# A change to a kernel

A Trainium2 kernel in raw Bass. Each change is traced through the code before it is run; then its result is given, and at the end why.

## The inputs

From the reference program:

~~~python
kernel_name = 'mk_decoder_postln_d1_seqx_r8_3b9038'
~~~

The reference program's inputs, by name, type and shape:

~~~text
x: float32 [4, 256, 256]
itok_BxS_13_99985: int32 [4, 256]
ctx_2048: float32 [4, 256, 256]
L0_attn_Wq: float32 [64, 256]
L0_attn_Wk: float32 [64, 256]
L0_attn_Wv: float32 [256, 256]
L0_attn_Wo: float32 [256, 256]
L0_ffn_Wr: float32 [256, 4]
L0_ffn_br: float32 [4]
L0_ffn_Wg: float32 [4, 256, 1024]
L0_ffn_Wu: float32 [4, 256, 1024]
L0_ffn_Wd: float32 [4, 1024, 256]
~~~

## The kernel

This version passes the check below. Parts that the changes do not touch are left out, as marked.

~~~python
from contextlib import ExitStack
import numpy as np
import concourse.bass as bass
from concourse import mybir
ALU = mybir.AluOpType
ACT = mybir.ActivationFunctionType
AX = mybir.AxisListType
F32 = mybir.dt.float32
F32R = mybir.dt.float32r
BF16 = mybir.dt.bfloat16
I32 = mybir.dt.int32
P = 128
D = 256
DK = D // P
BATCH, SEQ = 4, 256
TOKENS = BATCH * SEQ
CHUNKS = TOKENS // P
RANK = 64
E = 4
# ... lines 20 to 24 left out
T = (TOKENS + E * (P - 1)) // P
EPS = 1e-5
FAR = float(1 << 20)
LOG, TOK, ROW = D, D + E, 264
XL = D + E
QKW = DK * 2 * RANK
REGION = TOKENS
BLOCKS2 = E * (REGION // P) + 1
PIECE = 512
GU = DK * 2 * FQ
CHUNK = GU + (FQ // P) * D
SLOTS = 3
CW = E + D + E
EARLY = 3
# ... lines 39 to 46 stand in the diff
    scr1 = nc.dram_tensor("x1_sorted", (T * P, ROW), F32).ap()
    scr2 = nc.dram_tensor("x2_sorted", (BLOCKS2 * P, ROW), F32).ap()
    with ExitStack() as ctx:
        def sb(name, shape, dt=F32):
            return ctx.enter_context(nc.sbuf_tensor(name, shape, dt))
        def sem(name):
            return ctx.enter_context(nc.semaphore(name))
# ... lines 54 to 59 left out
        rows = sb("rows", [P, T, ROW])
        buf = sb("buf", [P, T, ROW])
# ... lines 62 to 65 left out
        br_all = sb("br_all", [P, E])
        logit = sb("logit", [P, T, E])
        nmr = sb("nmr", [P, 2])
        mv2 = sb("mv2", [P, T, 2])
        ve2 = sb("ve2", [P, T])
        nm2 = sb("nm2", [P, T])
        rstd2 = sb("rstd2", [P, T])
        nmr2 = sb("nmr2", [P, T])
        padrow = sb("padrow", [P, ROW])
        ident = sb("ident", [P, P])
        below = sb("below", [P, P], BF16)
        ones = sb("ones", [P, P], BF16)
# ... lines 78 to 82 left out
        begins = sb("begins", [P, E, CHUNKS])
# ... lines 84 to 88 left out
        prio = sb("prio", [P, E])
        mhalf = sb("mhalf", [P, T])
        idf = sb("idf", [P, CHUNKS])
        ge1 = sb("ge1", [P, E + 1, CHUNKS])
        m1 = sb("m1", [P, CHUNKS, E], BF16)
        m1cum = sb("m1cum", [P, CHUNKS + 1, E], BF16)
        pos1 = sb("pos1", [P, CHUNKS, E])
# ... lines 96 to 109 stand in the diff
        count3 = sb("count3", [P, 3, BLOCKS])
        slot_of = sb("slot_of", [P, BLOCKS])
        shift = sb("shift", [P, BLOCKS + 1])
        step_of = sb("step_of", [P, BLOCKS])
# ... lines 114 to 123 left out
        stats = sb("stats", [P, 2, 6])
        mv = sb("mv", [P, 2, 2, 2])
        rstd = sb("rstd", [P, 2, 2])
        lmax = sb("lmax", [P, T])
        lw = sb("lw", [P, T, E + 1])
        lwmax = sb("lwmax", [P, T])
# ... lines 130 to 151 left out
        CTXN, CTX = E * DK * D, E * DK * CW
        phase2 = w_hi[:, HALF + CTXN:HALF + CTXN + CTX + 4 * D].bitcast(F32)
        ctx_f = phase2[:, 0:CTX]
        ctx4 = ctx_f.rearrange("p (e k n) -> p e k n", e=E, k=DK)
# ... lines 156 to 158 left out
        def x2s(t, part):
            o = t * 2 * D + part * D
            return xr[:, o:o + D]
        bank = [ctx.enter_context(nc.psum_tensor(f"bank{i}", [P, 512], F32)) for i in range(8)]
# ... lines 163 to 169 stand in the diff
        d_aqk, d_avo, d_xT0, d_xT, d_x, d_ids, d_wr = (
            sem(n) for n in ("d_aqk", "d_avo", "d_xT0", "d_xT", "d_x", "d_ids", "d_wr"))
        d_init1, d_init2 = sem("d_init1"), sem("d_init2")
        d_chunk = [sem(f"d_chunk{i}") for i in range(SLOTS)]
        d_rows = [sem(f"d_rows{t}") for t in range(T)]
        d_scat1, d_scat2, d_out = [sem(f"d_scat1_{i}") for i in range(2)], [sem(f"d_scat2_{i}") for i in range(2)], sem("d_out")
        d_ctx = sem("d_ctx")
        consts = sem("consts")
        pad_ready = sem("pad_ready")
        wvo_done, wvo_copied = sem("wvo_done"), sem("wvo_copied")
        m1_ready, r1_done, route1 = sem("m1_ready"), sem("r1_done"), sem("route1")
        qk_done, z_done, s_done, t_done, o_done = (sem(n) for n in ("qk_done", "z_done", "s_done", "t_done", "o_done"))
        qk_copied, z_copied, exp_done, aT_copied = (sem(n) for n in ("qk_copied", "z_copied", "exp_done", "aT_copied"))
        negmax_ready, o_read = sem("negmax_ready"), sem("o_read")
        var_ready, rstd_ready, row_ready = sem("var_ready"), sem("rstd_ready"), sem("row_ready")
        split_hi, split_lo = sem("split_hi"), sem("split_lo")
        dve_step = sem("dve_step")
        x_done, xhi_done, xlo_done, g_done = (sem(n) for n in ("x_done", "xhi_done", "xlo_done", "g_done"))
        silu_done, h_done, ht_done, hhi_done, hlo_done = (
            sem(n) for n in ("silu_done", "h_done", "ht_done", "hhi_done", "hlo_done"))
        y_done, y_read = sem("y_done"), sem("y_read")
        d_ctxn = sem("d_ctxn")
        br_done, wrc_ready, m_done, router = (
            sem(n) for n in ("br_done", "wrc_ready", "m_done", "router"))
# ... lines 194 to 200 stand in the diff
        lexp_done, topw_ready = sem("lexp_done"), sem("topw_ready")
        out_ready = sem("out_ready")
        LN1, LN3 = 0, CHUNKS
        PIECES = CHUNK // PIECE
# ... lines 205 to 209 left out
                q, e = divmod(n, E)
                o = ((q % 2) * E + e) * CHUNK + i * PIECE
                got.append((stage[:, n % SLOTS, i * PIECE:(i + 1) * PIECE], w_hi[:, o:o + PIECE], w_lo[:, o:o + PIECE]))
            return got
# ... lines 214 to 227 stand in the diff
        def _(sp):
            xT_rows = xT_in.rearrange("p (k n) -> p k n", k=DK)
            def load_chunk(n):
                if n >= SLOTS:
                    sp.wait_ge(split_lo, pieces_to(n - SLOTS + 1))
                sp.dma_start(stage[:, n % SLOTS, :], wffn_in[n]).then_inc(d_chunk[n % SLOTS], 16)
            sp.dma_start(awt[:, 0:QKW], aw[:, 0:QKW]).then_inc(d_aqk, 16)
            sp.dma_start(xT[:, :, 0:SEQ], xT_rows[:, :, 0:SEQ]).then_inc(d_xT0, 16)
            sp.dma_start(awt[:, QKW:], aw[:, QKW:]).then_inc(d_avo, 16)
            sp.dma_start(xT[:, :, SEQ:], xT_rows[:, :, SEQ:]).then_inc(d_xT, 16)
# ... lines 238 to 250 stand in the diff
            for t in range(EARLY):
                sorted_rows(t)
# ... lines 253 to 258 stand in the diff
                return sp.value_load(row2[0:1, t:t + 1], min_val=0, max_val=(BLOCKS2 - 1) * P)
            def routed_row(t, r):
                sp.dma_start(rows[:, t, :], scr2[bass.ds(r, P), :]).then_inc(d_rows[t], 16)
            sp.wait_ge(row_table, 1)
            r = [first_row(t) for t in range(EARLY)]
            sp.wait_ge(d_scat2[0], 16 * ROUTED)
            for t in range(EARLY):
                routed_row(t, r[t])
            sp.wait_ge(row_table, 2)
            r = {t: first_row(t) for t in range(EARLY, EARLY + 2)}
            sp.wait_ge(d_scat2[1], 16 * (T - ROUTED))
            for t in range(EARLY, T):
# ... lines 271 to 275 left out
            sp.wait_ge(d_out, 16 * T)
        @block.gpsimd
        def _(pool):
            def const(ins):
                ins.then_inc(consts, 1)
                const.n += 1
# ... lines 282 to 288 left out
            const(g.memset(ones_f[:], 1.0))
            const(g.memset(ones32[:], 1.0))
            const(g.memset(shift[:, 0:1], 0.0))
            const(g.memset(mhalf[:], -0.5))
            const(g.memset(lw[:], 0.5))
            const(g.memset(buf[:, :, LOG:ROW], 0.0))
            const(g.iota(tile_no[:], pattern=[[1, T]], base=0, channel_multiplier=0,
                         allow_small_or_imprecise_dtypes=True))
            const(g.iota(tile_no1[:], pattern=[[1, T]], base=1, channel_multiplier=0,
                         allow_small_or_imprecise_dtypes=True))
            const(g.iota(begins[:], pattern=[[REGION, E], [P, CHUNKS]], base=0, channel_multiplier=0,
                         allow_small_or_imprecise_dtypes=True))
            const(g.iota(ends[:], pattern=[[REGION, E], [P, CHUNKS]], base=P, channel_multiplier=0,
                         allow_small_or_imprecise_dtypes=True))
            const(g.iota(expert_of[:].rearrange("p (e c) -> p e c", e=E), pattern=[[1, E], [0, CHUNKS]], base=0,
                         channel_multiplier=0, allow_small_or_imprecise_dtypes=True))
            const(g.iota(expert_from[:], pattern=[[CHUNKS, E - 1]], base=CHUNKS, channel_multiplier=0,
# ... lines 306 to 313 stand in the diff
                                  pattern=[[-1, P]], channel_multiplier=1))
            const(g.affine_select(out=below[:], in_=below[:], compare_op=ALU.is_gt, fill=0.0, base=0,
                                  pattern=[[1, P]], channel_multiplier=-1))
            const(g.iota(buf[:, 0:CHUNKS, TOK], pattern=[[P, CHUNKS]], base=0, channel_multiplier=1,
                         allow_small_or_imprecise_dtypes=True))
            assert const.n == CONSTS
            def split(k):
                _, _, src, hi, lo = all_pieces[k]
                pool.wait_ge(split_hi, k + 1)
                g.tensor_tensor(out=lo, in0=src, in1=hi.bitcast(F32), op=ALU.subtract).then_inc(split_lo, 1)
            def root(n, buf, i):
                pool.wait_ge(var_ready, n + 1)
                g.tensor_tensor(out=rstd[:, buf, i:i + 1], in0=mv[:, buf, i, 1:2], in1=mhalf[:, 0:1],
                                op=ALU.pow).then_inc(rstd_ready, 1)
            def scatter1(c):
                pool.wait_ge(row_ready, c + 1)
                g.indirect_dma_start(out=scr1, out_offset=bass.IndirectOffsetOnAxis(ap=slot1[:, c:c + 1], axis=0),
                                     in_=buf[:, c, :], in_offset=None, bounds_check=T * P - 1,
                                     oob_is_err=False).then_inc(d_scat1[c // (2 * SORTED)], 16)
            done = 0
            for _ in range(POOL_SPLITS[0]):
# ... lines 335 to 337 left out
            pool.wait_ge(d_init1, 16)
            for b in range(BATCH):
                for i in range(2):
                    root(LN1 + 2 * b + i, b % 2, i)
                for i in range(2):
                    scatter1(2 * b + i)
                for _ in range(POOL_SPLITS[b + 1]):
# ... lines 345 to 350 stand in the diff
                g.tensor_scalar(out=ve2[:, a:b], in0=mv2[:, a:b, 1], scalar1=EPS, scalar2=None,
                                op0=ALU.add).then_inc(pool_step, 1)
# ... lines 353 to 358 stand in the diff
                pool.wait_ge(nm2_ready, n + 1)
                g.tensor_tensor(out=nmr2[:, a:b], in0=nm2[:, a:b], in1=rstd2[:, a:b],
                                op=ALU.mult).then_inc(nmr2_ready, 1)
            def scatter2(t):
                pool.wait_ge(slot_ready, GROUP_OF[t] + 1)
                pool.wait_ge(x2_ready, t + 1)
# ... lines 365 to 383 stand in the diff
                    if q < NQ - 1:
                        for k in quarter_pieces(q + 1, t):
                            split(k)
            root(LN3, 0, 0)
            for t in range(T):
# ... lines 389 to 391 left out
                g.indirect_dma_start(out=out, out_offset=bass.IndirectOffsetOnAxis(ap=outidx[:, t:t + 1], axis=0),
                                     in_=buf[:, t, 0:D], in_offset=None, bounds_check=TOKENS - 1,
                                     oob_is_err=False).then_inc(d_out, 16)
        @block.tensor
        def _(pe):
            mm, tr = nc.tensor.matmul, nc.tensor.transpose
            def split_mm(dst, xhi, xlo, whi, wlo, start, stop):
# ... lines 399 to 404 stand in the diff
                for k in range(DK):
# ... lines 406 to 411 stand in the diff
            pe.wait_ge(d_avo, 16)
            for d in range(DK):
                for k in range(DK):
                    last = mm(pW[:, d * D:(d + 1) * D], wv[:, k, d * P:(d + 1) * P], woT[:, k, :],
                              start=k == 0, stop=k == DK - 1)
            last.then_inc(wvo_done, 1)
            pe.wait_ge(consts, CONSTS)
            pe.wait_ge(m1_ready, CHUNKS)
            R1 = pR1[:, 0:CHUNKS * E]
            mm(R1, below[:], m1[:].rearrange("p c e -> p (c e)"), start=True, stop=False)
            mm(R1, ones[:], m1cum[:, 0:CHUNKS, :].rearrange("p c e -> p (c e)"), start=False, stop=True)
            mm(pR1[:, 64:64 + E], ones[:], m1cum[:, CHUNKS, :], start=True, stop=True)
            mm(pR1[:, 72:72 + E], ones[:], m1cum[:, 2 * SORTED, :], start=True, stop=True).then_inc(r1_done, 1)
            pe.wait_ge(d_wr, 32)
            for k in range(DK):
                mm(pWrSum, ones_f[:], wr[:, k, :], start=k == 0, stop=k == DK - 1)
            mm(pBr, one_row[:], br[:], start=True, stop=True).then_inc(br_done, 1)
            def ctx_router():
# ... lines 430 to 432 left out
                for e in range(E):
                    for f in range(DK):
                        o = (e * DK + f) * E
                        for k in range(DK):
                            last = mm(pM[:, o:o + E], ctxn[:, e, k, f * P:(f + 1) * P], wrc[:, k, :],
                                      start=k == 0, stop=k == DK - 1)
                last.then_inc(m_done, 1)
            def z_of(b):
# ... lines 441 to 443 left out
                for i in range(2):
                    for k in range(DK):
                        o = b * SEQ + i * P
                        last = mm(pZ[:, i * D:(i + 1) * D], xT[:, k, o:o + P], wvo[:, k, :],
                                  start=k == 0, stop=k == DK - 1)
                last.then_inc(z_done, 1)
            def scores(b):
# ... lines 451 to 453 left out
                for i in range(2):
                    last = mm(pS[b % 2][:, i * SEQ:(i + 1) * SEQ], qk[:, b % 2, 0, i * P:(i + 1) * P],
                              qk[:, b % 2, 1, :], start=True, stop=True)
                last.then_inc(s_done, 1)
            def turn(b):
# ... lines 459 to 461 left out
                for j in range(2):
                    for i in range(2):
                        last = tr(pT[:, j * SEQ + i * P:j * SEQ + (i + 1) * P],
                                  at[:, b % 2, i, j * P:(j + 1) * P], ident[:])
                last.then_inc(t_done, 1)
            def mix(b):
# ... lines 468 to 470 left out
                for i in range(2):
                    if b >= 1:
                        pe.wait_ge(o_read, 2 * (b - 1) + i + 1)
                    for j in range(2):
                        last = mm(pO[i][:, 0:D], aT[:, b % 2, j, i * P:(i + 1) * P],
                                  zt[:, b % 2, j, :], start=j == 0, stop=j == 1)
                    last.then_inc(o_done, 1)
# ... lines 478 to 496 left out
            def tx(t):
                pe.wait_ge(d_rows[t], 16)
                if t >= 2:
                    pe.wait_ge(x1_copied, t - 1)
                for k in range(DK):
                    last = tr(pX[t % 2][:, k * P:(k + 1) * P], rows[:, t, k * P:(k + 1) * P], ident[:])
                last.then_inc(x_done, 1)
            def up(t):
                off = ctx_off(t)
# ... lines 506 to 508 left out
                for k in range(DK):
                    last = mm(pG[t % 2][:, 0:E + D], x1T[t % 2][:, k * P:(k + 1) * P], ctx_f[:, bass.ds(off + k * CW, E + D)],
                              start=k == 0, stop=k == DK - 1)
                last.then_inc(g_done, 1)
            def th(t):
                pe.wait_ge(h_done, t + 1)
                if t >= 1:
                    pe.wait_ge(h1_copied, t)
                for k in range(DK):
# ... lines 518 to 530 stand in the diff
                pe.wait_ge(mask_ready, n + 1)
# ... lines 532 to 538 stand in the diff
            pe.wait_ge(router, 2)
            pe.wait_ge(tables, 1)
# ... lines 541 to 546 stand in the diff
                    th(i - 1)
                    down(i - 2)
                    tx(i)
                    tx(i + 1)
                    up(i)
                else:
                    if i + 1 < T and i + 1 != EARLY:
# ... lines 554 to 569 stand in the diff
                    pe.wait_ge(xlo_done, t - 1)
                for k in range(DK):
                    last = tr(fX[t % 2][:, k * P:(k + 1) * P], rows[:, t, k * P:(k + 1) * P], ident[:])
                last.then_inc(x_done, 1)
# ... lines 574 to 577 left out
            def fup(j):
                q, t = items[j]
                off = w_off(j)
                if t == 0:
                    pe.wait_ge(split_lo, (q + 1) * Q_PIECES)
                if q == 0:
                    pe.wait_ge(xlo_done, t + 1)
                if j >= 2:
                    pe.wait_ge(h_done, T + j - 1)
                for k in range(DK):
                    w = bass.ds(off + ((q % 2) * E * CHUNK + k * 2 * FQ), 2 * FQ)
                    last = split_mm(fA[j % 2][:, :], x2s(t, 0)[:, k * P:(k + 1) * P], x2s(t, 1)[:, k * P:(k + 1) * P],
                                    w_hi[:, w], w_lo[:, w], k == 0, k == DK - 1)
                last.then_inc(g_done, 1)
            def fth(j):
# ... lines 593 to 595 left out
                for k in range(FQ // P):
                    last = tr(fH[j % 2][:, k * P:(k + 1) * P], hid[:, (T + j) % 2, k * P:(k + 1) * P], ident[:])
                last.then_inc(ht_done, 1)
            def fdown(j):
                q, t = items[j]
                pe.wait_ge(hlo_done, j + 1)
                if j >= 2:
                    pe.wait_ge(y_read, T + j - 1)
                b = j % 2
                off = offs.pop(j)
                for k in range(FQ // P):
                    w = bass.ds(off + ((q % 2) * E * CHUNK + GU + k * D), D)
                    last = split_mm(fY[j % 2][:, 0:D], hT[:, b, 0, k * P:(k + 1) * P], hT[:, b, 1, k * P:(k + 1) * P],
                                    w_hi[:, w], w_lo[:, w], k == 0, k == FQ // P - 1)
                last.then_inc(y_done, 1)
# ... lines 611 to 630 left out
        def _(act):
# ... lines 632 to 635 left out
            def copy_qk(b):
# ... lines 637 to 639 left out
                for w in range(2):
                    a(qk[:, b % 2, w, :], pQK[w * RANK:(w + 1) * RANK, 0:SEQ], ACT.Copy).then_inc(qk_copied, 1)
            def copy_z(b):
# ... lines 643 to 645 left out
                a(zt[:, b % 2, :, :].rearrange("p c d -> p (c d)"), pZ[:, :], ACT.Copy).then_inc(z_copied, 1)
# ... lines 647 to 653 left out
            def split(k):
                n, _, src, hi, _ = all_pieces[k]
                act.wait_ge(d_chunk[n % SLOTS], 16 * (n // SLOTS + 1))
                if n >= E:
                    act.wait_ge(y_done, T + (n // E - 1) * T)
                a(hi, src, ACT.Copy).then_inc(split_hi, 1)
            act.wait_ge(consts, CONSTS)
# ... lines 661 to 673 left out
            for b in range(BATCH):
# ... lines 675 to 677 left out
                a(aT[:, b % 2, :, :].rearrange("p j i -> p (j i)"), pT[:, :], ACT.Copy).then_inc(aT_copied, 1)
                if b + 1 < BATCH:
                    exps(b + 1)
                if b + 2 < BATCH:
                    copy_qk(b + 2)
# ... lines 683 to 692 stand in the diff
            a(ctx4[:, :, :, 0:E], wrc[:].unsqueeze(1).broadcast_to([P, E, DK, E]), ACT.Copy).then_inc(router, 1)
            act.wait_ge(m_done, 1)
            a(ctx4[:, :, :, E + D:CW], pM.rearrange("p (e k n) -> p e k n", e=E, k=DK), ACT.Copy).then_inc(router, 1)
            def x1copy(t):
# ... lines 697 to 699 left out
                a(x1T[t % 2], pX[t % 2][:, 0:D], ACT.Copy).then_inc(x1_copied, 1)
            def silu(t):
# ... lines 702 to 704 left out
                a(rows[:, t, LOG:LOG + E], pG[t % 2][:, 0:E], ACT.Copy)
                a(gate[:, t % 2, :], pG[t % 2][:, E:E + D], ACT.Silu).then_inc(silu_done, 1)
            def h1copy(t):
                act.wait_ge(ht_done, t + 1)
                if t >= 2:
# ... lines 710 to 719 stand in the diff
                    h1copy(i - 1)
                    x1copy(i)
                    x1copy(i + 1)
                    silu(i)
                else:
                    if i + 1 < T and i + 1 != EARLY:
                        x1copy(i + 1)
                    if i < T:
                        silu(i)
                    if 1 <= i:
# ... lines 730 to 737 stand in the diff
            def fsilu(j):
                act.wait_ge(g_done, T + j + 1)
                act.wait_ge(h_done, T + j - 1)
                a(gate[:, (T + j) % 2, :], fA[j % 2][:, 0:FQ], ACT.Silu).then_inc(silu_done, 1)
            def fhhi(j):
                act.wait_ge(ht_done, T + j + 1)
                act.wait_ge(y_done, T + j - 1)
                a(hT[:, j % 2, 0, :], fH[j % 2][:, 0:FQ], ACT.Copy).then_inc(hhi_done, 1)
            def norm_row(t):
                act.wait_ge(nmr_ready, t + 1)
                a(buf[:, t, 0:D], buf[:, t, 0:D], ACT.Identity, bias=nmr[:, t % 2:t % 2 + 1],
                  scale=rstd[:, t % 2, 0:1]).then_inc(out_ready, 1)
            fxhi(0)
            for i in range(len(items) + 4):
                if i == EARLY:
# ... lines 753 to 771 left out
                if i == T:
                    a(lexp[:], rows[:, :, LOG:LOG + E], ACT.Exp).then_inc(lexp_done, 1)
        @block.vector
        def _(dve):
            v = nc.vector
            steps = [0]
            def step(ins):
                steps[0] += 1
                ins.then_inc(dve_step, 1)
                dve.wait_ge(dve_step, steps[0])
            def per_block(counts):
                return counts.unsqueeze(2).broadcast_to([P, E, CHUNKS])
            def by_expert(row):
                return row.rearrange("p (e c) -> p e c", e=E)
# ... lines 786 to 788 left out
            def early_flags(counts):
                step(v.tensor_tensor(out=by_expert(whole[:]), in0=per_block(counts), in1=ends[:], op=ALU.is_ge))
                running(nth[:], whole[:])
# ... lines 792 to 816 left out
            def maxes(b):
                dve.wait_ge(s_done, b + 1)
                v.tensor_reduce(out=negmax[:, b % 2, :], in_=pS[b % 2][:, :].rearrange("p (i j) -> p i j", i=2),
                                axis=AX.X, op=ALU.max, negate=True).then_inc(negmax_ready, 1)
# ... lines 821 to 853 left out
            v.tensor_tensor(out=slot1[:], in0=key1[:], in1=moved[:], op=ALU.add).then_inc(route1, 1)
# ... lines 855 to 860 left out
            def row_moments(b, i):
                c = 2 * b + i
                row = buf[:, c, 0:D]
                dve.wait_ge(o_done, c + 1)
                v.scalar_tensor_tensor(out=row, in0=pO[i][:, 0:D], scalar=rinv[:, b % 2, i:i + 1],
                                       in1=row, op0=ALU.mult, op1=ALU.add).then_inc(o_read, 1)
# ... lines 867 to 870 left out
            def row_norm(b, i):
                dve.wait_ge(rstd_ready, LN1 + 2 * b + i + 1)
                row = buf[:, 2 * b + i, 0:D]
                v.scalar_tensor_tensor(out=row, in0=row, scalar=mv[:, b % 2, i, 0:1],
                                       in1=rstd[:, b % 2, i:i + 1].broadcast_to([P, D]),
                                       op0=ALU.subtract, op1=ALU.mult).then_inc(row_ready, 1)
# ... lines 877 to 885 left out
            def hidden(t):
                dve.wait_ge(silu_done, t + 1)
                if t >= 2:
                    dve.wait_ge(ht_done, t - 1)
# ... lines 890 to 900 stand in the diff
            def choose(n):
# ... lines 902 to 947 stand in the diff
                                     in1=tile_no[:, 0:w].unsqueeze(2).broadcast_to([P, w, BLOCKS]), op=ALU.is_le))
                step(v.tensor_reduce(out=block_no[:, a:b], in_=is_slot[:, a:b, :], axis=AX.X, op=ALU.add))
                v.scalar_tensor_tensor(out=row2[:, a:b], in0=block_no[:, a:b], scalar=float(P), in1=ones_f[:, 0:w],
                                       op0=ALU.mult, op1=ALU.mult).then_inc(row_table, 1)
                step(v.tensor_tensor(out=past[:, a:b, :], in0=block_no[:, a:b].unsqueeze(2).broadcast_to([P, w, E - 1]),
                                     in1=expert_from[:].unsqueeze(1).broadcast_to([P, w, E - 1]), op=ALU.is_ge))
                step(v.tensor_reduce(out=expert[:, a:b], in_=past[:, a:b, :], axis=AX.X, op=ALU.add))
                v.scalar_tensor_tensor(out=off2[:, a:b], in0=expert[:, a:b], scalar=float(CHUNK), in1=ones_f[:, 0:w],
# ... lines 956 to 999 stand in the diff
                v.tensor_tensor(out=hid[:, (T + j) % 2, :], in0=fA[j % 2][:, FQ:2 * FQ], in1=gate[:, (T + j) % 2, :],
                                op=ALU.mult).then_inc(h_done, 1)
            def fhlo(j):
                dve.wait_ge(hhi_done, j + 1)
                v.tensor_tensor(out=hT[:, j % 2, 1, :], in0=fH[j % 2][:, 0:FQ],
                                in1=hT[:, j % 2, 0, :].bitcast(F32), op=ALU.subtract).then_inc(hlo_done, 1)
            def fsum(j):
                q, t = items[j]
                dve.wait_ge(y_done, T + j + 1)
                if q == 0:
                    v.tensor_copy(acc[:, t, :], fY[j % 2][:, 0:D]).then_inc(y_read, 1)
                elif q < NQ - 1:
                    v.tensor_tensor(out=acc[:, t, :], in0=fY[j % 2][:, 0:D], in1=acc[:, t, :],
                                    op=ALU.add).then_inc(y_read, 1)
                if q == NQ - 2:
                    dve.wait_ge(y_read, T + j + 1)
                    step(v.scalar_tensor_tensor(out=acc[:, t, :], in0=acc[:, t, :], scalar=topw[:, t:t + 1],
                                                in1=rows[:, t, 0:D], op0=ALU.mult, op1=ALU.add))
            def gates():
                dve.wait_ge(lexp_done, 1)
                step(v.reduce_sum(lsum[:], lexp[:], AX.X))
                step(v.reciprocal(topw[:], lsum[:]))
                step(v.tensor_copy(outidx[:], rows[:, :, TOK]))
            def finish(t):
                dve.wait_ge(y_done, T + len(items) - T + t + 1)
                r = buf[:, t, 0:D]
                v.scalar_tensor_tensor(out=r, in0=fY[(len(items) - T + t) % 2][:, 0:D], scalar=topw[:, t:t + 1],
                                       in1=acc[:, t, :], op0=ALU.mult, op1=ALU.add).then_inc(y_read, 1)
                dve.wait_ge(y_read, len(items) + t + 1)
                step(v.bn_stats(stats[:, t % 2, :], r))
                step(v.bn_aggr(mv[:, t % 2, 0, :], stats[:, t % 2, :]))
                variance_eps(t % 2, 0).then_inc(var_ready, 1)
            def finish_norm(t):
                dve.wait_ge(rstd_ready, LN3 + t + 1)
                if t >= 2:
# ... lines 1035 to 1041 stand in the diff
                    fxlo(i)
# ... lines 1043 to 1049 stand in the diff
                    if 1 <= i <= len(items):
                        fhlo(i - 1)
                if 2 <= i <= len(items) + 1 - T:
                    fsum(i - 2)
# ... lines 1054 to 1095 left out
~~~

## The check

Each version is built for the chip and then run in the instruction-level simulator with its race detector on. The run must end, and the outputs must be finite and agree with the reference within bounds. A version can fail by a data race, a semaphore race, a deadlock, NaN or inf, wrong values, a read of memory that it has not written, or a refusal by the build. The simulator fills memory that was never written with NaN and refuses most reads of bytes that still belong to an earlier tile. The race detector takes semaphore waits and drains, with what follows from them, as order. Queue order serves between TensorE's matmuls and transposes, except in the row-tile case below; on another engine it does not order a compute instruction's write after an earlier compute instruction's read, whatever the distance. It also counts as data races, when nothing orders them, two engines on one PSUM bank and 32-partition quadrant, reads included; two matmuls from different row tiles of one tiling mode into one bank and quadrant; and two Pool instructions in which different Q7 cores both read or both write the same 16 partitions, the cores being counted from each operand's start partition. A wait on an engine's compute instruction covers its earlier compute instructions. Most reads of SBUF or PSUM bytes last written under another tensor's name are refused, padding included.

## Change 1, to the kernel above

~~~diff
--- before.py
+++ after.py
@@ -39,8 +39,10 @@
 LATE = T - EARLY
 SORTED = BATCH - 1
 ROUTED = 7
+WHOLE1 = -(-(TOKENS - E * (P - 1)) // P)
 BLOCKS = E * CHUNKS
-GROUPS = [(0, 4), (4, 7), (7, 9), (9, 11)]
+GROUPS = [(0, 3), (3, 5), (5, 7), (7, 9), (9, 11)]
+ADDED_BY_PE = (T - 2, T - 1)
 GROUP_OF = {t: n for n, (a, b) in enumerate(GROUPS) for t in range(a, b)}
 GROUP_ENDING = {b - 1: n for n, (a, b) in enumerate(GROUPS)}
 def route_kernel(nc, aw, xT_in, x_in, ids_in, wr_in, br_in, ctx_in, ctxn_in, wffn_in, out):
@@ -96,14 +98,13 @@
         key1 = sb("key1", [P, CHUNKS])
         moved = sb("moved", [P, CHUNKS])
         slot1 = sb("slot1", [P, CHUNKS], I32)
-        m2 = sb("m2", [P, T, E], BF16)
-        base8 = sb("base8", [P, T + 2, E], BF16)
+        m2 = sb("m2", [P, T, E + 1], BF16)
+        base8 = sb("base8", [P, T + 2, E + 1], BF16)
         prio2 = sb("prio2", [P, T, E])
-        pos2 = sb("pos2", [P, T, E])
-        slot2f = sb("slot2f", [P, T])
+        pos2 = sb("pos2", [P, T, E + 1])
         slot2 = sb("slot2", [P, T], I32)
         valid = sb("valid", [P, T])
-        far = sb("far", [P, T])
+        nrs2 = sb("nrs2", [P, T])
         whole = sb("whole", [P, BLOCKS])
         nth = sb("nth", [P, BLOCKS])
         flags = sb("flags", [P, 3, BLOCKS])
@@ -163,7 +164,7 @@
         pQK, pZ, pS, pT, pR1, pW = bank[0], bank[1], bank[2:4], bank[4], bank[6], bank[7]
         pO = [bank[5], bank[7]]
         pX, pG, pH, pY = [bank[0], bank[7]], [bank[1], bank[5]], bank[2], [bank[3], bank[4]]
-        pR = bank[6][:, 0:(T + 2) * E].rearrange("p (t e) -> p t e", e=E)
+        pR = bank[6][:, 0:(T + 2) * (E + 1)].rearrange("p (t e) -> p t e", e=E + 1)
         pWrSum, pBr, pM = bank[5][:, 0:E], bank[5][:, 8:8 + E], pR1[:, 160:160 + E * DK * E]
         fX = [bank[0], bank[7]]
         fA, fH, fY = [bank[1], bank[5]], [bank[2], bank[6]], [bank[3], bank[4]]
@@ -194,7 +195,9 @@
         aggr_ready, x1_copied, h1_copied = sem("aggr_ready"), sem("x1_copied"), sem("h1_copied")
         aggr2_ready, rstd2_ready, nmr2_ready, nm2_ready = (
             sem(n) for n in ("aggr2_ready", "rstd2_ready", "nmr2_ready", "nm2_ready"))
-        pool_step, lw_half = sem("pool_step"), sem("lw_half")
+        pool_step, valid_step, valid_ready = sem("pool_step"), sem("valid_step"), sem("valid_ready")
+        y_evicted = sem("y_evicted")
+        nrs_ready, shift2_ready = sem("nrs_ready"), sem("shift2_ready")
         x2_ready, nmr_ready = sem("x2_ready"), sem("nmr_ready")
         mask_ready, r_done, slot_ready = (sem(n) for n in ("mask_ready", "r_done", "slot_ready"))
         tables, row_table = sem("tables"), sem("row_table")
@@ -214,14 +217,14 @@
         all_pieces = [(n, i) + p for n in range(NQ * E) for i, p in enumerate(piece_list(n))]
         Q_PIECES = E * PIECES
         ACT_SPLITS = [2, 1, 3, 2, 2, 2]
-        POOL_SPLITS = [4, 1, 1, 1, 5]
+        POOL_SPLITS = [4, 0, 0, 0, 8]
         assert sum(ACT_SPLITS) == sum(POOL_SPLITS) == Q_PIECES
         share = [0, 1, 1, 2, 1, 2, 1, 2, 1, 1, 0]
         assert sum(share) == Q_PIECES and len(share) == T
         def quarter_pieces(q, t):
             a = q * Q_PIECES + sum(share[:t])
             return range(a, a + share[t])
-        CONSTS = 22
+        CONSTS = 23
         items = [(q, t) for q in range(NQ) for t in range(T)]
         block = ctx.enter_context(nc.Block())
         @block.sync
@@ -238,13 +241,16 @@
             load_chunk(0)
             sp.dma_start(buf[:, 0:CHUNKS, 0:D], x_in.rearrange("p (c d) -> p c d", c=CHUNKS)).then_inc(d_x, 16)
             sp.wait_ge(pad_ready, 1)
-            sp.dma_start(scr1.rearrange("(p r) c -> p r c", p=P),
-                         padrow[:].unsqueeze(1).broadcast_to([P, T, ROW])).then_inc(d_init1, 16)
+            sp.dma_start(scr1[WHOLE1 * P:T * P, :].rearrange("(p r) c -> p r c", p=P),
+                         padrow[:].unsqueeze(1).broadcast_to([P, T - WHOLE1, ROW])).then_inc(d_init1, 16)
             load_chunk(1)
             sp.dma_start(ctxn, ctxn_in.rearrange("p (e k f) -> p e k f", e=E, k=DK)).then_inc(d_ctxn, 16)
             load_chunk(2)
             sp.dma_start(ctx4[:, :, :, E:E + D], ctx_in.rearrange("p (e k d) -> p e k d", e=E, k=DK)).then_inc(d_ctx, 16)
             load_chunk(3)
+            pads2 = scr2.rearrange("(p r) c -> p r c", p=P)
+            HALF2 = BLOCKS2 // 2
+            sp.dma_start(pads2[:, 0:HALF2, :], padrow[:].unsqueeze(1).broadcast_to([P, HALF2, ROW])).then_inc(d_init2, 16)
             def sorted_rows(t):
                 sp.dma_start(rows[:, t, :], scr1[t * P:(t + 1) * P, :]).then_inc(d_rows[t], 16)
             sp.wait_ge(d_scat1[0], 16 * 2 * SORTED)
@@ -253,6 +259,8 @@
             sp.wait_ge(d_scat1[1], 16 * (CHUNKS - 2 * SORTED))
             for t in range(EARLY, T):
                 sorted_rows(t)
+            sp.dma_start(pads2[:, HALF2:BLOCKS2, :],
+                         padrow[:].unsqueeze(1).broadcast_to([P, BLOCKS2 - HALF2, ROW])).then_inc(d_init2, 16)
             for n in range(E, E + SLOTS):
                 load_chunk(n)
             def first_row(t):
@@ -306,8 +314,9 @@
                          allow_small_or_imprecise_dtypes=True))
             const(g.iota(prio[:], pattern=[[-1, E]], base=E, channel_multiplier=0,
                          allow_small_or_imprecise_dtypes=True))
-            const(g.iota(base8[:], pattern=[[0, T + 2], [REGION // P, E]], base=0, channel_multiplier=0,
+            const(g.iota(base8[:, :, 0:E], pattern=[[0, T + 2], [REGION // P, E]], base=0, channel_multiplier=0,
                          allow_small_or_imprecise_dtypes=True))
+            const(g.memset(base8[:, :, E:E + 1], FAR / P))
             pool.wait_ge(consts, const.n)
             g.memset(padrow[:, TOK:TOK + 1], FAR).then_inc(pad_ready, 1)
             const(g.affine_select(out=ident[:], in_=ident[:], compare_op=ALU.is_equal, fill=0.0, base=0,
@@ -345,6 +354,15 @@
                     split(done)
                     done += 1
             assert done == Q_PIECES
+            def validity():
+                for t in range(T):
+                    pool.wait_ge(d_rows[t], 16)
+                g.tensor_copy(buf[:, :, TOK], rows[:, :, TOK]).then_inc(valid_step, 1)
+                g.tensor_scalar(out=valid[:], in0=rows[:, :, TOK], scalar1=float(TOKENS), scalar2=None,
+                                op0=ALU.is_lt).then_inc(valid_step, 1)
+                pool.wait_ge(valid_step, 2)
+                g.tensor_tensor(out=prio2[:], in0=prio[:].unsqueeze(1).broadcast_to([P, T, E]),
+                                in1=valid[:].unsqueeze(2).broadcast_to([P, T, E]), op=ALU.mult).then_inc(valid_ready, 1)
             def root2(n):
                 a, b = GROUPS[n]
                 pool.wait_ge(aggr2_ready, n + 1)
@@ -353,6 +371,8 @@
                 pool.wait_ge(pool_step, n + 1)
                 g.tensor_tensor(out=rstd2[:, a:b], in0=ve2[:, a:b], in1=mhalf[:, a:b],
                                 op=ALU.pow).then_inc(rstd2_ready, 1)
+                if b > ROUTED:
+                    return
                 g.tensor_scalar(out=nm2[:, a:b], in0=mv2[:, a:b, 0], scalar1=-1.0, scalar2=None,
                                 op0=ALU.mult).then_inc(nm2_ready, 1)
                 pool.wait_ge(rstd2_ready, n + 1)
@@ -365,19 +385,18 @@
                 g.indirect_dma_start(out=scr2, out_offset=bass.IndirectOffsetOnAxis(ap=slot2[:, t:t + 1], axis=0),
                                      in_=buf[:, t, :], in_offset=None, bounds_check=E * REGION - 1,
                                      oob_is_err=False).then_inc(d_scat2[t // ROUTED], 16)
-            pool.wait_ge(d_init2, 16)
+            validity()
             root2(0)
-            for t in range(3):
-                scatter2(t)
             root2(1)
-            for t in range(3, 6):
+            pool.wait_ge(d_init2, 32)
+            for t in range(0, 3):
                 scatter2(t)
             root2(2)
-            scatter2(6)
-            for t in range(7, 9):
+            for t in range(3, ROUTED):
                 scatter2(t)
             root2(3)
-            for t in range(9, T):
+            root2(4)
+            for t in range(ROUTED, T):
                 scatter2(t)
             for q in range(NQ):
                 for t in range(T):
@@ -399,6 +418,10 @@
                 mm(dst, xhi, whi, start=start, stop=False)
                 mm(dst, xhi, wlo, start=False, stop=False)
                 return mm(dst, xlo, whi, start=False, stop=stop)
+            idle_rhs = ones[:].unsqueeze(1).broadcast_to([P, 4, P])
+            def idle_products(n):
+                for _ in range(n):
+                    mm(bank[2][:, :].rearrange("p (a b) -> p a b", a=4), ones[:], idle_rhs, start=True, stop=True)
             def qk_of(b):
                 if b >= 1:
                     pe.wait_ge(qk_copied, 2 * b)
@@ -406,6 +429,8 @@
                     last = mm(pQK[:, 0:SEQ], wqk[:, k, :], xT[:, k, b * SEQ:(b + 1) * SEQ],
                               start=k == 0, stop=k == DK - 1)
                 last.then_inc(qk_done, 1)
+            pe.wait_ge(consts, CONSTS)
+            idle_products(2)
             pe.wait_ge(d_aqk, 16)
             pe.wait_ge(d_xT0, 16)
             qk_of(0)
@@ -518,13 +543,17 @@
                     last = tr(pH[:, k * P:(k + 1) * P], hid[:, t % 2, k * P:(k + 1) * P], ident[:])
                 last.then_inc(ht_done, 1)
             def down(t):
-                pe.wait_ge(h1_copied, t + 1)
                 if t >= 2:
                     pe.wait_ge(y_read, t - 1)
+                if t in ADDED_BY_PE:
+                    pe.wait_ge(silu_done, t + 1)
+                    mm(pY[t % 2][:, 0:D + E], ident[:], rows[:, t, 0:XL], start=True, stop=False)
+                pe.wait_ge(h1_copied, t + 1)
                 off = offs.pop(t)
                 for k in range(DK):
                     last = mm(pY[t % 2][:, 0:D + E], h1T[t % 2][:, k * P:(k + 1) * P],
-                              ctx_f[:, bass.ds(off + (k * CW + E), D + E)], start=k == 0, stop=k == DK - 1)
+                              ctx_f[:, bass.ds(off + (k * CW + E), D + E)],
+                              start=k == 0 and t not in ADDED_BY_PE, stop=k == DK - 1)
                 last.then_inc(y_done, 1)
             def rank(n):
                 a, b = GROUPS[n]
@@ -532,7 +561,7 @@
                 mm(pR[:, a:b, :], below[:], m2[:, a:b, :], start=False, stop=False, skip_group_check=True)
                 for s in range(a, b):
                     end = T + 2 if s < ROUTED else T + 1
-                    last = mm(pR[:, s + 1:end, :], ones[:], m2[:, s:s + 1, :].broadcast_to([P, end - s - 1, E]),
+                    last = mm(pR[:, s + 1:end, :], ones[:], m2[:, s:s + 1, :].broadcast_to([P, end - s - 1, E + 1]),
                               start=False, stop=s == T - 1, skip_group_check=True)
                 last.then_inc(r_done, 1)
             pe.wait_ge(d_ctx, 16)
@@ -541,6 +570,7 @@
             pe.wait_ge(route1, 1)
             mm(pR[:, :, :], ones[:], base8[:], start=True, stop=False, skip_group_check=True)
             pe.wait_ge(o_read, CHUNKS)
+            idle_products(4)
             tx(0)
             for i in range(T + 2):
                 if i == EARLY:
@@ -554,16 +584,20 @@
                         tx(i + 1)
                     if i < T:
                         up(i)
-                    if i == 7:
-                        rank(0)
                     if 1 <= i <= T:
                         th(i - 1)
                     if i == 10:
-                        rank(1)
+                        rank(2)
                     if 2 <= i:
                         down(i - 2)
-            rank(2)
+                    if i == 6:
+                        rank(0)
+                    if i == 8:
+                        rank(1)
+            idle_products(10)
             rank(3)
+            idle_products(4)
+            rank(4)
             def ftx(t):
                 pe.wait_ge(d_rows[t], 32)
                 if t >= 2:
@@ -683,10 +717,6 @@
                 splits(ACT_SPLITS[2 + b])
                 if b + 2 < BATCH:
                     copy_z(b + 2)
-                if b == 0:
-                    act.wait_ge(pad_ready, 1)
-                    act.dma_start(scr2.rearrange("(p r) c -> p r c", p=P),
-                                  padrow[:].unsqueeze(1).broadcast_to([P, BLOCKS2, ROW])).then_inc(d_init2, 16)
             assert done[0] == Q_PIECES
             a(gate[:, 0, 0:1], ones_f[:, 0:1], ACT.Silu)
             act.wait_ge(wrc_ready, 1)
@@ -710,10 +740,23 @@
                     act.wait_ge(y_done, t - 1)
                 a(h1T[t % 2], pH[:, 0:D], ACT.Copy).then_inc(h1_copied, 1)
             def norm2(t):
-                act.wait_ge(nmr2_ready, GROUP_OF[t] + 1)
+                if t < ROUTED:
+                    act.wait_ge(nmr2_ready, GROUP_OF[t] + 1)
+                else:
+                    act.wait_ge(shift2_ready, t - ROUTED + 1)
                 a(buf[:, t, 0:D], buf[:, t, 0:D], ACT.Identity, bias=nmr2[:, t:t + 1],
                   scale=rstd2[:, t:t + 1]).then_inc(x2_ready, 1)
-            NORMS_AT = {6: (0,), 7: (1, 2), 8: (3,), 9: (4, 5), 10: (6,)}
+            def shift2(n):
+                s, e = GROUPS[n]
+                act.wait_ge(rstd2_ready, n + 1)
+                a(nrs2[:, s:e], rstd2[:, s:e], ACT.Copy, scale=-1.0).then_inc(nrs_ready, 1)
+                act.wait_ge(nrs_ready, n - GROUP_OF[ROUTED] + 1)
+                for t in range(s, e):
+                    a(nmr2[:, t:t + 1], mv2[:, t, 0:1], ACT.Identity, scale=nrs2[:, t:t + 1]).then_inc(shift2_ready, 1)
+            def evict(t):
+                act.wait_ge(y_done, t + 1)
+                a(buf[:, t, 0:XL], pY[t % 2][:, 0:XL], ACT.Copy).then_inc(y_evicted, 1)
+            NORMS_AT = {6: (0, 1), 7: (2,), 8: (3, 4), 10: (5, 6)}
             x1copy(0)
             for i in range(T + 1):
                 if i == EARLY:
@@ -730,8 +773,12 @@
                         h1copy(i - 1)
                 for t in NORMS_AT.get(i, ()):
                     norm2(t)
-            for t in range(ROUTED, T):
-                norm2(t)
+            for t in ADDED_BY_PE:
+                evict(t)
+            for n in range(GROUP_OF[ROUTED], len(GROUPS)):
+                shift2(n)
+                for t in range(*GROUPS[n]):
+                    norm2(t)
             def fxhi(t):
                 act.wait_ge(x_done, T + t + 1)
                 a(x2s(t, 0), fX[t % 2][:, 0:D], ACT.Copy).then_inc(xhi_done, 1)
@@ -890,11 +937,16 @@
                 v.tensor_tensor(out=hid[:, t % 2, :], in0=pG[t % 2][:, E:E + D], in1=gate[:, t % 2, :],
                                 op=ALU.mult).then_inc(h_done, 1)
             def residual(t):
-                dve.wait_ge(y_done, t + 1)
-                v.tensor_tensor(out=buf[:, t, 0:XL], in0=pY[t % 2][:, 0:XL], in1=rows[:, t, 0:XL],
-                                op=ALU.add).then_inc(y_read, 1)
-                dve.wait_ge(y_read, t + 1)
-                step(v.bn_stats(stats[:, t % 2, :], buf[:, t, 0:D]))
+                if t in ADDED_BY_PE:
+                    dve.wait_ge(y_evicted, t - ADDED_BY_PE[0] + 1)
+                    v.bn_stats(stats[:, t % 2, :], buf[:, t, 0:D]).then_inc(y_read, 1)
+                    dve.wait_ge(y_read, t + 1)
+                else:
+                    dve.wait_ge(y_done, t + 1)
+                    v.tensor_tensor(out=buf[:, t, 0:XL], in0=pY[t % 2][:, 0:XL], in1=rows[:, t, 0:XL],
+                                    op=ALU.add).then_inc(y_read, 1)
+                    dve.wait_ge(y_read, t + 1)
+                    step(v.bn_stats(stats[:, t % 2, :], buf[:, t, 0:D]))
                 last = v.bn_aggr(mv2[:, t, :], stats[:, t % 2, :])
                 if t in GROUP_ENDING:
                     last.then_inc(aggr2_ready, 1)
@@ -902,46 +954,29 @@
                 a, b = GROUPS[n]
                 w = b - a
                 lm = buf[:, a:b, LOG:LOG + E]
+                if n == 0:
+                    dve.wait_ge(valid_ready, 1)
                 dve.wait_ge(rstd2_ready, n + 1)
-                if w == 1:
-                    step(v.scalar_tensor_tensor(out=logit[:, a, :], in0=buf[:, a, LOG:LOG + E], scalar=rstd2[:, a:b],
-                                                in1=br_all[:], op0=ALU.mult, op1=ALU.add))
-                    step(v.tensor_reduce(out=lmax[:, a:b], in_=logit[:, a:b, :], axis=AX.X, op=ALU.max))
-                    step(v.scalar_tensor_tensor(out=lw[:, a, 0:E], in0=logit[:, a, :], scalar=lmax[:, a:b],
-                                                in1=prio2[:, a, :], op0=ALU.is_ge, op1=ALU.mult))
-                else:
-                    step(v.tensor_tensor(out=logit[:, a:b, :], in0=lm,
-                                         in1=rstd2[:, a:b].unsqueeze(2).broadcast_to([P, w, E]), op=ALU.mult))
-                    step(v.tensor_tensor(out=logit[:, a:b, :], in0=logit[:, a:b, :],
-                                         in1=br_all[:].unsqueeze(1).broadcast_to([P, w, E]), op=ALU.add))
-                    step(v.tensor_reduce(out=lmax[:, a:b], in_=logit[:, a:b, :], axis=AX.X, op=ALU.max))
-                    step(v.tensor_tensor(out=lw[:, a:b, 0:E], in0=logit[:, a:b, :],
-                                         in1=lmax[:, a:b].unsqueeze(2).broadcast_to([P, w, E]), op=ALU.is_ge))
-                    step(v.tensor_tensor(out=lw[:, a:b, 0:E], in0=lw[:, a:b, 0:E], in1=prio2[:, a:b, :], op=ALU.mult))
+                step(v.tensor_tensor(out=logit[:, a:b, :], in0=lm,
+                                     in1=rstd2[:, a:b].unsqueeze(2).broadcast_to([P, w, E]), op=ALU.mult))
+                step(v.tensor_tensor(out=logit[:, a:b, :], in0=logit[:, a:b, :],
+                                     in1=br_all[:].unsqueeze(1).broadcast_to([P, w, E]), op=ALU.add))
+                step(v.tensor_reduce(out=lmax[:, a:b], in_=logit[:, a:b, :], axis=AX.X, op=ALU.max))
+                step(v.tensor_tensor(out=lm, in0=logit[:, a:b, :],
+                                     in1=lmax[:, a:b].unsqueeze(2).broadcast_to([P, w, E]), op=ALU.subtract))
+                step(v.scalar_tensor_tensor(out=lw[:, a:b, 0:E], in0=lm, scalar=0.0, in1=prio2[:, a:b, :],
+                                            op0=ALU.is_ge, op1=ALU.mult))
                 step(v.tensor_reduce(out=lwmax[:, a:b], in_=lw[:, a:b, :], axis=AX.X, op=ALU.max))
-                v.tensor_tensor(out=m2[:, a:b, :], in0=lw[:, a:b, 0:E],
-                                in1=lwmax[:, a:b].unsqueeze(2).broadcast_to([P, w, E]),
+                v.tensor_tensor(out=m2[:, a:b, :], in0=lw[:, a:b, :],
+                                in1=lwmax[:, a:b].unsqueeze(2).broadcast_to([P, w, E + 1]),
                                 op=ALU.is_equal).then_inc(mask_ready, 1)
-                v.tensor_tensor(out=lm, in0=logit[:, a:b, :],
-                                in1=lmax[:, a:b].unsqueeze(2).broadcast_to([P, w, E]), op=ALU.subtract)
             def place(n):
                 a, b = GROUPS[n]
                 dve.wait_ge(mask_ready, n + 1)
                 dve.wait_ge(r_done, n + 1)
                 step(v.tensor_tensor(out=pos2[:, a:b, :], in0=pR[:, a:b, :], in1=m2[:, a:b, :], op=ALU.mult))
-                step(v.tensor_reduce(out=slot2f[:, a:b], in_=pos2[:, a:b, :], axis=AX.X, op=ALU.add))
-                v.tensor_tensor(out=slot2[:, a:b], in0=slot2f[:, a:b], in1=far[:, a:b],
-                                op=ALU.add).then_inc(slot_ready, 1)
-            def validity(a, b):
-                for t in range(a, b):
-                    dve.wait_ge(d_rows[t], 16)
-                v.tensor_copy(buf[:, a:b, TOK], rows[:, a:b, TOK])
-                step(v.tensor_scalar(out=valid[:, a:b], in0=rows[:, a:b, TOK], scalar1=float(TOKENS), scalar2=None,
-                                     op0=ALU.is_lt))
-                step(v.tensor_scalar(out=far[:, a:b], in0=valid[:, a:b], scalar1=-FAR, scalar2=FAR, op0=ALU.mult,
-                                     op1=ALU.add))
-                step(v.tensor_tensor(out=prio2[:, a:b, :], in0=prio[:].unsqueeze(1).broadcast_to([P, b - a, E]),
-                                     in1=valid[:, a:b].unsqueeze(2).broadcast_to([P, b - a, E]), op=ALU.mult))
+                with nc.allow_low_precision(reason="row numbers below 2^21, exact in the sum's fp32"):
+                    v.tensor_reduce(out=slot2[:, a:b], in_=pos2[:, a:b, :], axis=AX.X, op=ALU.add).then_inc(slot_ready, 1)
             def row_tables(a, b):
                 w = b - a
                 step(v.tensor_tensor(out=is_slot[:, a:b, :], in0=nth[:].unsqueeze(1).broadcast_to([P, w, BLOCKS]),
@@ -956,44 +991,45 @@
                                        op0=ALU.mult, op1=ALU.mult).then_inc(tables, 1)
             def early_tables():
                 dve.wait_ge(r_done, GROUP_OF[ROUTED - 1] + 1)
-                early_flags(pR[:, T + 1, :])
+                early_flags(pR[:, T + 1, 0:E])
                 row_tables(0, EARLY)
                 early_chosen()
             def late_tables():
-                step(v.tensor_tensor(out=by_expert(whole[:]), in0=per_block(pR[:, T, :]), in1=begins[:], op=ALU.is_gt))
+                step(v.tensor_tensor(out=by_expert(whole[:]), in0=per_block(pR[:, T, 0:E]), in1=begins[:], op=ALU.is_gt))
                 step(v.tensor_tensor(out=whole[:], in0=whole[:], in1=flags[:, 0, :], op=ALU.subtract))
                 running(nth[:], whole[:])
                 row_tables(EARLY, T)
+            def fxlo(t):
+                dve.wait_ge(xhi_done, t + 1)
+                v.tensor_tensor(out=x2s(t, 1), in0=fX[t % 2][:, 0:D], in1=x2s(t, 0).bitcast(F32),
+                                op=ALU.subtract).then_inc(xlo_done, 1)
             for i in range(T):
                 if i == EARLY:
                     residual(i - 2)
                 hidden(i)
-                if i == 2:
-                    validity(0, EARLY)
-                if i == 6:
+                if i == 5:
                     choose(0)
-                if i == 9:
-                    choose(1)
-                if i == 10:
-                    place(1)
-                if i >= 2 and i != EARLY:
-                    residual(i - 2)
-                if i == EARLY + 2:
-                    validity(EARLY, T)
                 if i == 7:
                     place(0)
+                    choose(1)
+                if i == 9:
+                    place(1)
+                    choose(2)
+                if i == 10:
+                    place(2)
+                    residual(i - 3)
+                if i >= 2 and i != EARLY and i != 9:
+                    residual(i - 2)
+            early_tables()
             residual(9)
-            early_tables()
-            choose(2)
             residual(10)
-            place(2)
             choose(3)
             place(3)
+            choose(4)
+            place(4)
+            fxlo(0)
+            fxlo(1)
             late_tables()
-            def fxlo(t):
-                dve.wait_ge(xhi_done, t + 1)
-                v.tensor_tensor(out=x2s(t, 1), in0=fX[t % 2][:, 0:D], in1=x2s(t, 0).bitcast(F32),
-                                op=ALU.subtract).then_inc(xlo_done, 1)
             def fhidden(j):
                 dve.wait_ge(silu_done, T + j + 1)
                 dve.wait_ge(ht_done, T + j - 1)
@@ -1035,7 +1071,6 @@
                     dve.wait_ge(out_ready, t - 1)
                 v.scalar_tensor_tensor(out=nmr[:, t % 2:t % 2 + 1], in0=mv[:, t % 2, 0, 0:1], scalar=-1.0,
                                        in1=rstd[:, t % 2, 0:1], op0=ALU.mult, op1=ALU.mult).then_inc(nmr_ready, 1)
-            fxlo(0)
             for i in range(len(items) + 3):
                 if i == EARLY:
                     fhlo(i - 1)
@@ -1043,7 +1078,7 @@
                     fxlo(i + 1)
                     fhidden(i)
                 else:
-                    if i + 1 < T and i + 1 != EARLY:
+                    if 1 <= i and i + 1 < T and i + 1 != EARLY:
                         fxlo(i + 1)
                     if i < len(items):
                         fhidden(i)
~~~

### Trace

1. Hunks in order.
 - Constants: WHOLE1 = ceil(516/128) = 5 (T = 1532//128 = 11), five GROUPS, ADDED_BY_PE = (9, 10).
 - Tiles: m2, base8 and pos2 gain a fifth column; slot2f and far go; nrs2 arrives. pR in bank 6 grows from 52 to 65 columns.
 - Semaphores: valid_step, valid_ready, y_evicted, nrs_ready, shift2_ready in; lw_half out. POOL_SPLITS becomes [4,0,0,0,8]; CONSTS becomes 23.
 - SP: the scr1 pad covers rows 640 to 1407 only; the scr2 pad moves from ACT to SP in two halves.
 - Pool: base8 iota plus memset, validity(), root2 returning early, a new scatter order.
 - PE: idle_products on bank 2, an identity product in down(9) and down(10), moved rank calls.
 - ACT: shift2, evict, NORMS_AT. DVE: residual, choose, place, the schedule, fxlo.

2. Constants. Pool adds one `const(g.memset(base8[:, :, E:E + 1], FAR / P))`, so 22 becomes 23, and the assert matches. FAR/P = 8192 is exact in bf16. The ones product gives 128·8192 = 2^20 in column E and e·1024 in the others.

3. Does the fifth column replace `far` correctly? lw column E holds 0.5 from the memset. A valid row has prio 4..1, so lwmax ≥ 1 and m2[E] = 0. An invalid row has zeros, so lwmax = 0.5 and m2[E] = 1. Its slot is then 2^20 plus a rank, above `bounds_check=E * REGION - 1`, and is dropped. The int32 reduce has one nonzero term below 2^24 and sits inside allow_low_precision. The numbers come out as before.

4. scr1 rows 0 to 639 are no longer padded. Does anything read them unwritten? 1024 tokens over 4 experts have at least (1024−508)/128, hence 5, whole blocks; the first 768 tokens give 3. This is safe if slot1 places whole blocks before partial ones. The lines that form `moved` are left out. The three rows of flags and count3 fit an order of early, other whole, partial, and nothing printed contradicts it. The remaining 768 rows = 128·6 match T − WHOLE1 = 6.

5. scr2 pad: HALF2 = 16 and 17 blocks, both incrementing d_init2. Pool waits 32, the full sum, before the first scatter2, so neither half can be outstanding. SP issues the second half after sorted_rows and before load_chunk(4), so it needs nothing from scatter2. The removed ACT wait on pad_ready has SP's own in its place.

6. Splits: Q_PIECES = 12, so PIECES = 3. load_chunk(3) needs three lo splits; Pool does four before the batches. The other eight follow scatter1(7). ACT's hi splits do not wait for lo; load_chunk(4) waits later. There is no cycle.

7. Pool validity waits for every d_rows[t] at 16. All come after both d_scat1 waits on SP, so writing `buf[:, :, TOK]` cannot meet a scatter1 still reading buf. valid_step 2 orders its reads before the scatters that free rows. prio2 reaches DVE by `dve.wait_ge(valid_ready, 1)`. DVE lost its d_rows waits, but y_done follows PE's tx, which waits d_rows.

8. Bank 6: can PE's rank(n) meet a DVE read of pR? DVE order is choose(0); place(0), choose(1); place(1), choose(2); place(2), early_tables; choose(3), place(3); choose(4), place(4), late_tables. rank(n) waits mask_ready n+1, raised by choose(n), which follows place(n−1) and, for n = 3, early_tables. The base product waits route1, tables and router, after the old pR1 reads, column 64 included. fth(1), the next bank 6 writer, consumes fhidden(1), after late_tables; its wait line is left out.

9. Deadlock trace.
 - Group 0 ends with residual(2) at DVE i=4. choose(0) at i=5 needs rstd2_ready 1, from root2(0), which needs aggr2_ready 1. PE rank(0) at the end of i=6 needs mask_ready 1. DVE i=7 place(0) needs r_done 1.
 - choose(1) needs aggr2_ready 2 from residual(4), i=6. rank(1) at PE i=8 follows; place(1) at i=9.
 - choose(2) needs root2(2), which sits behind scatter2(0..2). Those need slot_ready 1 (i=7) and x2_ready 3 (ACT i=6 and 7). aggr2_ready 3 comes from residual(6), i=8. rank(2) at PE i=10 precedes down(8), whose y_read 7 is already met. place(2), then residual(7) and residual(8), run.
 - ACT i=10 norms 5 and 6 need nmr2_ready 3, from root2(2). down(9) needs y_read 8, down(10) needs 9. evict(9) and evict(10) feed residuals 9 and 10, then aggr2_ready 5, root2(4), choose(4), rank(4). The chain ends.

10. down(9), down(10): the identity product reads rows[:, t, 0:260]. Columns 256 to 259 are written by ACT before the instruction that raises silu_done, and the wait t+1 covers it. start=True opens the group and the k products use start=False. y_read t−1 frees the bank; for t=10, residual(8) has read bank 3. Next writers are fdown(0) and fdown(1), behind DVE work after residual(10), itself after y_evicted 2.

11. stats reuse: residual(9) writes stats[:, 1], read by residual(7)'s bn_aggr. early_tables' step waits lie between and cover it. residual(10) writes stats[:, 0], last read in residual(8), covered too. bn_aggr waits y_read t+1.

12. shift2: rstd2_ready n+1 carries aggr2_ready through Pool, so mv2 is complete. nrs_ready counts 1 and 2; shift2_ready 1..4 matches `t - ROUTED + 1`. Groups 0 to 2 keep the Pool path, as `b > ROUTED` holds only for 3 and 4. nmr2 columns are disjoint. x2_ready rises in tile order.

13. idle_products write bank 2 (pS[0], pH, fH[0]). The first call precedes all users. The second follows o_read 8, past the softmax of batch 2. The third follows down(10)'s `pe.wait_ge(h1_copied, t + 1)`, the last pH read. No reader takes these values.

14. choose: subtract writes lm in place under a step, then is_ge 0 picks the maximum exactly, as before. The later scatter waits slot_ready, so the logits are complete. The scalar_tensor_tensor has an immediate and two-dimensional free patterns; the Trainium skill does not say that this is refused.

15. fxlo(0) and fxlo(1) precede late_tables. Could xhi_done 2 depend on late tables? ftx(0) and ftx(1) wait `d_rows[t], 32`, served by SP after row_table 1 and d_scat2[0]. The PE loop head is left out; the printed lines need only the early tables. The DVE loop's `1 <= i` drops the duplicate fxlo(1), and i=1 gives fxlo(2).

16. Weighing: no printed line gives a fault. The riskiest new access is sorted_rows(3) and (4) reading unpadded scr1, closed by the whole-block count if the hidden slot order is as step 4 takes it. Next is rank against pR reads, closed by mask_ready n+1. Forecast: it passes.

Verdict before the run: it passes the check (chance of passing: 82 in 100).

### Result

The version passed the check. It also gave the right result on a Trainium2 chip.

## Why change 1 passed

A near version failed with a semaphore race:

~~~text
SemaphoreRace: Activation (I-4186) increments semaphore 163:y_read from 9 to 10 and is not ordered after DVE (I-4955)'s wait for it >= 9, which can be met by DVE (I-4953) (incremented it to 9) and also by this update: on hardware the wait may pass after either.
~~~

From that version to this one:

~~~diff
--- before.py
+++ after.py
@@ -197,4 +197,5 @@
             sem(n) for n in ("aggr2_ready", "rstd2_ready", "nmr2_ready", "nm2_ready"))
         pool_step, valid_step, valid_ready = sem("pool_step"), sem("valid_step"), sem("valid_ready")
+        y_evicted = sem("y_evicted")
         nrs_ready, shift2_ready = sem("nrs_ready"), sem("shift2_ready")
         x2_ready, nmr_ready = sem("x2_ready"), sem("nmr_ready")
@@ -755,5 +756,5 @@
             def evict(t):
                 act.wait_ge(y_done, t + 1)
-                a(buf[:, t, 0:XL], pY[t % 2][:, 0:XL], ACT.Copy).then_inc(y_read, 1)
+                a(buf[:, t, 0:XL], pY[t % 2][:, 0:XL], ACT.Copy).then_inc(y_evicted, 1)
             NORMS_AT = {6: (0, 1), 7: (2,), 8: (3, 4), 10: (5, 6)}
             x1copy(0)
@@ -937,10 +938,14 @@
                                 op=ALU.mult).then_inc(h_done, 1)
             def residual(t):
-                if t not in ADDED_BY_PE:
+                if t in ADDED_BY_PE:
+                    dve.wait_ge(y_evicted, t - ADDED_BY_PE[0] + 1)
+                    v.bn_stats(stats[:, t % 2, :], buf[:, t, 0:D]).then_inc(y_read, 1)
+                    dve.wait_ge(y_read, t + 1)
+                else:
                     dve.wait_ge(y_done, t + 1)
                     v.tensor_tensor(out=buf[:, t, 0:XL], in0=pY[t % 2][:, 0:XL], in1=rows[:, t, 0:XL],
                                     op=ALU.add).then_inc(y_read, 1)
-                dve.wait_ge(y_read, t + 1)
-                step(v.bn_stats(stats[:, t % 2, :], buf[:, t, 0:D]))
+                    dve.wait_ge(y_read, t + 1)
+                    step(v.bn_stats(stats[:, t % 2, :], buf[:, t, 0:D]))
                 last = v.bn_aggr(mv2[:, t, :], stats[:, t % 2, :])
                 if t in GROUP_ENDING:
~~~

The place that could most easily break is the hand-over of tiles 9 and 10 from PE to ACT to DVE. For them ACT now empties the PSUM bank with `evict`, and DVE takes only the moments, yet `y_read` still has to count tiles in order for `down` and for DVE's own wait `y_read, t + 1`.

In the near version `evict` incremented `y_read` itself. `evict(9)` waits only for `y_done` 10, and nothing orders it after DVE's wait for `y_read >= 9`, which belongs to tile 8, or after DVE's own increment to 9. The message says so: Activation's increment from 9 to 10 is not ordered after that DVE wait, which could be met by DVE's own increment to 9 or by ACT's. The wait could then pass before tile 8's sum was complete (tile 8, since the message's count of 9 is `t + 1` in `dve.wait_ge(y_read, t + 1)`).

Here `evict` raises `y_evicted`, and DVE alone raises `y_read` in this phase: `v.bn_stats(stats[:, t % 2, :], buf[:, t, 0:D]).then_inc(y_read, 1)`, after `dve.wait_ge(y_evicted, t - ADDED_BY_PE[0] + 1)`. Each increment thus follows DVE's earlier waits on its own queue. The new semaphore has one incrementer, with values 1 and 2. The deciding rule, that a wait must not be meetable by the increment it counts and also by another one that is not ordered after the wait or after the counted one, comes from the message.

The trace in hindsight. Step 7's "All come after both d_scat1 waits on SP" does not hold for tiles 0 to 2, which SP loads after the wait on `d_scat1[0]` alone. Step 7's conclusion stands, because `validity()` also waits for tiles 3 to 10, which follow both waits. Step 9's "evict(9) and evict(10) feed residuals 9 and 10" and step 10's "y_read t−1 frees the bank" touch the deciding place, but as a deadlock and a bank question. No step asked who increments `y_read` against which wait, so the semaphore-race risk was never closed, and step 16 named sorted_rows on unpadded scr1 as riskiest instead.

Step 4 rested on the left-out lines that form `moved`; the result settles, for the tested inputs, that no unwritten scr1 row was read. Steps 8 and 15 rested on the left-out wait of `fth` and the left-out PE loop head; the pass settles both in the simulator. Step 14's doubt about the two-dimensional `scalar_tensor_tensor` is settled: the build accepted it and the chip gave the right result.

To carry over. When the read-out of some tiles moves to another engine, check each increment of the shared counting semaphore against the waits for lower values: a second engine's increment must be ordered after them or after the increments they count, or have its own semaphore.
